# A change to a kernel

A Trainium2 kernel in raw Bass. Each change is traced through the code before it is run; then its result is given, and at the end why.

## The inputs

From the reference program:

~~~python
kernel_name = 'mk_macaron_d1_jaxref_r8_90a7e0'
_drawn_inputs = setup_inputs
def setup_inputs(seed: int=0):
    np.random.seed(seed)
    _w = jnp.asarray
    def _L0_attn_setup():
        import jax, jax.numpy as jnp
        import numpy as np
        N_HEAD = 16
        EPS = 1e-05
        ROPE_BASE = 10000.0
        key = jax.random.key(seed)
        ks = jax.random.split(key, 6)
        B, T, C = (2, 256, 128)
        s = 0.02
        return {'x': jax.random.normal(ks[0], (B, T, C), dtype=jnp.float32), 'wq': jax.random.normal(ks[1], (C, C), dtype=jnp.float32) * s, 'wk': jax.random.normal(ks[2], (C, C), dtype=jnp.float32) * s, 'wv': jax.random.normal(ks[3], (C, C), dtype=jnp.float32) * s, 'wproj': jax.random.normal(ks[4], (C, C), dtype=jnp.float32) * s, 'g_rms': jnp.ones((C // N_HEAD,), dtype=jnp.float32)}
    _L0_attn_in = _L0_attn_setup()
    def _L0_ffn_setup():
        import jax, jax.numpy as jnp
        import numpy as np
        D_MODEL, D_FF, N_EXP = (128, 512, 8)
        key = jax.random.key(seed)
        ks = jax.random.split(key, 8)
        s = lambda fan_in: 1.0 / np.sqrt(fan_in)
        x = jax.random.normal(ks[0], (4, 256, D_MODEL), dtype=jnp.float32)
        Wr = jax.random.uniform(ks[1], (N_EXP, D_MODEL), jnp.float32, -s(D_MODEL), s(D_MODEL))
        br = jax.random.uniform(ks[2], (N_EXP,), jnp.float32, -s(D_MODEL), s(D_MODEL))
        W1 = jax.random.uniform(ks[3], (N_EXP, D_FF, D_MODEL), jnp.float32, -s(D_MODEL), s(D_MODEL))
        b1 = jax.random.uniform(ks[4], (N_EXP, D_FF), jnp.float32, -s(D_MODEL), s(D_MODEL))
        W2 = jax.random.uniform(ks[5], (N_EXP, D_MODEL, D_FF), jnp.float32, -s(D_FF), s(D_FF))
        b2 = jax.random.uniform(ks[6], (N_EXP, D_MODEL), jnp.float32, -s(D_FF), s(D_FF))
        return {'x': x, 'Wr': Wr, 'br': br, 'W1': W1, 'b1': b1, 'W2': W2, 'b2': b2}
    _L0_ffn_in = _L0_ffn_setup()
    _d = {'L0_attn_x': _L0_attn_in['x'], 'L0_attn_wq': _L0_attn_in['wq'], 'L0_attn_wk': _L0_attn_in['wk'], 'L0_attn_wv': _L0_attn_in['wv'], 'L0_attn_wproj': _L0_attn_in['wproj'], 'L0_attn_g_rms': _L0_attn_in['g_rms'], 'L0_ffn_Wr': _L0_ffn_in['Wr'], 'L0_ffn_br': _L0_ffn_in['br'], 'L0_ffn_W1': _L0_ffn_in['W1'], 'L0_ffn_b1': _L0_ffn_in['b1'], 'L0_ffn_W2': _L0_ffn_in['W2'], 'L0_ffn_b2': _L0_ffn_in['b2']}
    _x0 = _d['L0_attn_x']
    _d['L0_attn_x'] = jax.random.normal(jax.random.fold_in(jax.random.key(seed), 1), (16, 256, 128), dtype=_x0.dtype)
    del _x0
    return _d
def setup_inputs(seed=0):
    import zlib
    import numpy as np
    out = dict(_drawn_inputs(seed))
    spreads = {'L0_attn_g_rms': (1.0, 0.6)}
    factors = {'L0_attn_wq': 6.196, 'L0_attn_wk': 8.0, 'L0_attn_wv': 5.443, 'L0_attn_wproj': 5.307}
    for name, (base, spread) in spreads.items():
        noise = np.random.default_rng([zlib.crc32(name.encode()), seed]).standard_normal(out[name].shape)
        drawn = base * np.exp(spread * noise) if base else spread * noise
        out[name] = jnp.asarray(drawn.astype(out[name].dtype))
    for name, factor in factors.items():
        out[name] = (out[name] * factor).astype(out[name].dtype)
    return out
~~~

## The kernel

This version passes the check below. Parts that the changes do not touch are left out, as marked.

~~~python
import concourse.bass as bass
from concourse import mybir
from contextlib import ExitStack
import numpy as np
P = 128
SEQ_TILES = 2
N_SEQ = 16
N_TILES = N_SEQ * SEQ_TILES
T = SEQ_TILES * P
N_HEAD = 16
HD = P // N_HEAD
N_EXP = 8
D_FF = 512
FC = D_FF // P
EPS = 1e-5
S_TILES = N_TILES + N_EXP - 1
N_PAIR = N_TILES // 2
CH = 4
N_CHUNK = N_TILES // CH
GH = 4
# ... lines 21 to 53 left out
CAP = N_TILES * P + P
R_X2 = 15
ROUTE_LOTS = ((0, 18), (18, 26), (26, 32))
# ... lines 57 to 67 left out
FULL = ROUTE_LOTS[1][1] - N_EXP + 1
# ... lines 69 to 73 left out
LAST = {"moments": 4, "variance": 5, "inverse": 6, "logits": 6, "hot": 7, "seen": 8, "rank": 10, "place": 9,
# ... lines 75 to 77 left out
def program(nc, x, wqkvT, wpT, g_rms, wrT, br, w1T, b1, w2T, b2,
            ident, before, ones, expert_rank, tile_start, rope_cos, rope_sin, out):
    F32, F32R, I32, BF16 = mybir.dt.float32, mybir.dt.float32r, mybir.dt.int32, mybir.dt.bfloat16
    ALU, ACT, AX = mybir.AluOpType, mybir.ActivationFunctionType, mybir.AxisListType.X
# ... lines 82 to 90 left out
    with ctx:
        def sb(name, shape, dt=F32):
            return ctx.enter_context(nc.sbuf_tensor(name, shape, dt))
# ... lines 94 to 109 left out
        Unit = sb("Unit", [P, P])
        Wr = sb("Wr", [P, N_EXP])
        Wr32 = sb("Wr32", [P, 32])
# ... lines 113 to 119 stand in the diff
        G8 = sb("G8", [P, HD])
        Cos = sb("Cos", [P, SEQ_TILES, HD])
        Sin = sb("Sin", [P, SEQ_TILES, HD])
# ... lines 123 to 126 left out
        Dm = sb("Dm", [P, N_TILES])
        Var = sb("Var", [P, N_TILES])
        LnVar = sb("LnVar", [P, N_TILES])
# ... lines 130 to 137 stand in the diff
        Pad = sb("Pad", [P, N_EXP])
        PadI = sb("PadI", [P, N_EXP], I32)
        End = sb("End", [P, N_EXP])
# ... lines 141 to 152 left out
        OffF = sb("OffF", [P, S_TILES])
        OffI = sb("OffI", [P, S_TILES], I32)
        Counts = sb("Counts", [P, N_EXP])
# ... lines 156 to 162 stand in the diff
        ModF = sb("ModF", [P, N_TILES], BF16)
        DivF = sb("DivF", [P, N_TILES], BF16)
        Col = sb("Col", [P, P, 2], BF16)
        Tile = sb("Tile", [P, S_TILES, 2], BF16)
        FromEnd = sb("FromEnd", [P, N_TILES], BF16)
        Row = sb("Row", [P, 1])
        AtCol = sb("AtCol", [P, N_PAIR, P, 2], BF16)
# ... lines 170 to 176 stand in the diff
        Xs2 = AtCol[:].rearrange("p b d i -> p (b d i)").bitcast(F32)[:, 0:R_X2 * ROW].rearrange("p (u r) -> p u r", r=ROW)
        Xr = sb("Xr", [P, 2, P])
# ... lines 179 to 198 left out
        Smax = sb("Smax", [P, 2, SEQ_TILES, P])
        NmaxT = sb("NmaxT", [P, 2, T], F32R)
# ... lines 201 to 208 stand in the diff
        route_in = sem("route_in")
        b1_in = sem("b1_in")
# ... lines 211 to 217 left out
        step_done = sem("step_done")
# ... lines 219 to 237 left out
        lot_out = [sem(f"lot_out{i}") for i in range(len(ROUTE_LOTS))]
# ... lines 239 to 245 left out
        totals_ready = sem("totals_ready")
        after_ready = sem("after_ready")
# ... lines 248 to 252 left out
        tok_ps = sem("tok_ps")
        tok_ready = sem("tok_ready")
# ... lines 255 to 292 left out
        exp_ready = sem("exp_ready")
        rden_ready = sem("rden_ready")
# ... lines 295 to 301 stand in the diff
        STATS_AT = {(-3, 1)[c - 2] if c < 4 else 8 * c - 26: c + 2 for c in range(2, N_CHUNK)}
        ROOT_AT = {(-2, 2)[c - 2] if c < 4 else 8 * c - 23: c + 2 for c in range(2, N_CHUNK)}
        POOL_LOTS = 6
        GATHER_AT = {}
        for j in range(GROUPS[1], N_TILES):
            GATHER_AT.setdefault(GATHER_STEP[j - GROUPS[1]], []).append(j)
# ... lines 308 to 314 stand in the diff
        def seq(n, lead):
            b, r = divmod(n + lead, N_GRP)
# ... lines 317 to 337 left out
        use7["rank", len(ROUTE_LOTS) - 1] = len(use7) + 1
        rank_sems = {i: (filled6, emptied6, use6["rank", i]) for i in RANK_AT.values()}
        rank_sems[len(ROUTE_LOTS) - 1] = filled7, emptied7, use7["rank", len(ROUTE_LOTS) - 1]
# ... lines 341 to 358 left out
        def count(first, n, u):
            return len([t for t in range(first, n + 1) if t % R_YS == u])
        @block.sync
        def _(sp):
            for dst, src in ((I, ident), (Wr, wrT)):
                sp.dma_start(dst[:], src).then_inc(turn_in, 16)
# ... lines 365 to 371 stand in the diff
            half = N_EXP * D_FF // 2
            sp.dma_start(W1[:, 0:half], w1T[:, 0:half]).then_inc(w1_in, 16)
            sp.wait_ge(const_done, N_CONST)
# ... lines 375 to 378 left out
            sp.dma_start(B2[:], b2.partition_broadcast(P)).then_inc(b2_in, 16)
            sp.dma_start(W1[:, half:], w1T[:, half:]).then_inc(w1_in, 16)
            for a in (0, half):
                sp.dma_start(W2[:, a:a + half], w2T[:, a:a + half]).then_inc(w2_in, 16)
            def late_loads():
                for dst, src in ((G8, g_rms.partition_broadcast(P)), (Cos, rope_cos), (Sin, rope_sin)):
                    sp.dma_start(dst[:], src).then_inc(rope_in, 16)
                sp.dma_start(Wqkv[:, 0:2 * P], wqkvT[:, 0:2 * P]).then_inc(rope_in, 16)
                sp.dma_start(Wqkv[:, 2 * P + N_EXP:3 * P + N_EXP], wqkvT[:, 2 * P:3 * P]).then_inc(rope_in, 16)
                for g in range(N_GRP):
                    for h in range(GH):
                        at = 2 * GH * HD * (g // 2) + 2 * HD * h + HD * (g % 2)
                        sp.dma_start(Wp[at:at + HD, 0:P], wpT[HD * (GH * g + h):HD * (GH * g + h + 1), :]).then_inc(wp_in, 16)
# ... lines 392 to 403 left out
            def fetch_tile(t):
# ... lines 405 to 407 left out
                first = sp.value_load(OffI[0:1, t:t + 1], min_val=0, max_val=N_EXP * CAP)
                sp.dma_start(Xs2[:, t % R_X2, :], slots[ds(first, P), :]).then_inc(x2_in[t % R_X2], 16)
            sp.wait_ge(offs_ready, 1)
            for i in range(2):
                sp.wait_ge(lot_out[i], 16 * (ROUTE_LOTS[i][1] - ROUTE_LOTS[i][0]))
# ... lines 413 to 415 left out
            for e in range(N_EXP):
                first = sp.value_load(SentI[0:1, e:e + 1], min_val=0, max_val=N_EXP * CAP - P)
                sp.dma_start(slots[ds(first, P), :], Sent[:]).then_inc(sent_out, 16)
            sp.wait_ge(offs_ready, 2)
            sp.wait_ge(sent_out, 16 * (N_EXP + 1))
            sp.wait_ge(lot_out[2], 16 * (ROUTE_LOTS[2][1] - ROUTE_LOTS[2][0]))
# ... lines 422 to 425 left out
        @block.gpsimd
        def _(pool):
# ... lines 428 to 434 stand in the diff
            nc.gpsimd.memset(HL[:, :, :, :, :, 3, :].rearrange("p u q t h d -> p (u q t h) d").bitcast(F32), 0.0).then_inc(const_done, 1)
            nc.gpsimd.memset(Vg[:], 0.0).then_inc(const_done, 1)
            nc.gpsimd.iota(Region[:], [[CAP, N_EXP]], channel_multiplier=0, allow_small_or_imprecise_dtypes=True).then_inc(const_done, 1)
            nc.gpsimd.iota(Id[:], [[P, N_TILES]], channel_multiplier=1).then_inc(const_done, 1)
            nc.gpsimd.memset(Sent[:], 0.0).then_inc(const_done, 1)
            pool.wait_ge(const_done, 12)
            nc.gpsimd.iota(Sent[:, P + 2:P + 3].bitcast(I32), [[0, 1]], base=N_TILES * P, channel_multiplier=0).then_inc(const_done, 1)
            nc.gpsimd.memset(Vg[:].rearrange("p u t k c -> p (u t k) c")[:, :, 0:GH * 32]
# ... lines 443 to 449 stand in the diff
                    pool.wait_ge(y_ready, t - R_XS + 1)
                pool.indirect_dma_start(
                    Xs[:, u, 0:P + 2], None, rows,
                    bass.IndirectOffsetOnAxis(ap=TokI[:, t:t + 1], axis=0),
# ... lines 454 to 457 left out
            def place(i, j):
                if j == ROUTE_LOTS[i][0]:
# ... lines 460 to 477 left out
            def lot_layernorm(i):
# ... lines 479 to 485 left out
                pt(Dm[:, r], St[:, r, 1], St[:, r, 4], ALU.subtract)
# ... lines 487 to 489 left out
                pt(Dm[:, r], Dm[:, r], Dm[:, r], ALU.mult).then_inc(lot_terms, 1)
                ps(Mean[:, r], Mean[:, r], 0.5, None, ALU.mult)
                ps(Var[:, r], Var[:, r], 1.0 / P, EPS, ALU.mult, ALU.add)
                pool.wait_ge(lot_terms, done + 2)
                ps(Dm[:, r], Dm[:, r], 0.25, None, ALU.mult).then_inc(lot_terms, 1)
                pool.wait_ge(lot_terms, done + 3)
                pt(Var[:, r], Var[:, r], Dm[:, r], ALU.add).then_inc(ln_var, 1)
            def rope(b, tt):
# ... lines 498 to 504 left out
                nc.gpsimd.tensor_tensor(Rot[:, u, :, tt, :].rearrange("p q (h d) -> p q h d", d=HD), heads,
                                        RopeA[:, tt].unsqueeze(2).to_broadcast([P, 2, N_HEAD, HD]), ALU.mult)
                half = HD // 2
                swapped = RotB[:, :, tt, :].rearrange("p q (h d) -> p q h d", d=HD)
                for a, c in ((0, half), (half, 0)):
                    last = nc.gpsimd.tensor_tensor(swapped[:, :, :, a:a + half], heads[:, :, :, c:c + half],
                                                   RopeB[:, tt, :, a:a + half].unsqueeze(2).to_broadcast([P, 2, N_HEAD, half]),
                                                   ALU.mult)
                last.then_inc(rot_terms, 1)
                if tt == 1:
                    j = SEQ_TILES * b
                    pool.wait_ge(std_ready, lot(j))
                    nc.gpsimd.tensor_tensor(Lg[:, j:j + SEQ_TILES, :], QkRaw[:, u, :, 2 * P:2 * P + N_EXP],
                                            Std[:, j:j + SEQ_TILES].unsqueeze(2).to_broadcast([P, SEQ_TILES, N_EXP]),
                                            ALU.mult).then_inc(logit_in, 1)
                pool.wait_ge(rot_terms, 2 * b + tt + 1)
                nc.gpsimd.tensor_tensor(Rot[:, u, :, tt, :], Rot[:, u, :, tt, :], RotB[:, :, tt, :], ALU.add).then_inc(rot_ready, 1)
            def split(b):
# ... lines 523 to 536 left out
                for qk, lo in LOW:
                    hl = HL[:, u, qk].rearrange("p t h s d -> p (t h) s d")
                    last = nc.gpsimd.tensor_tensor(hl[:, :, lo, :], Rn[:, u, n * qk:n * qk + n],
                                                   hl[:, :, 0, :].bitcast(F32), ALU.subtract)
                last.then_inc(hl_ready, 1)
            def lot_logits():
                r = slice(*ROUTE_LOTS[0])
                shape = [P, r.stop - r.start, N_EXP]
                pool.wait_ge(ln_rstd, N_LOT + 2)
                nc.gpsimd.tensor_tensor(NegMr[:, r], Mean[:, r], Rstd[:, r], ALU.mult).then_inc(lg_terms, 1)
                pool.wait_ge(emptied7, use7["proj", r.stop // SEQ_TILES - 1])
                nc.gpsimd.tensor_tensor(Lg[:, r], Lg[:, r], Rstd[:, r].unsqueeze(2).to_broadcast(shape), ALU.mult).then_inc(lg_terms, 1)
                pool.wait_ge(lg_terms, 2)
                nc.gpsimd.tensor_scalar(NegMr[:, r], NegMr[:, r], -1.0, None, ALU.mult).then_inc(ln_shift, 1)
                nc.gpsimd.tensor_tensor(Lg[:, r], Lg[:, r], Br[:].unsqueeze(1).to_broadcast(shape), ALU.add).then_inc(lg_ready, 1)
            def step(n):
# ... lines 553 to 562 left out
                if n == POOL_NORM_AT:
                    lot_layernorm(N_LOT + 1)
                if n == POOL_LOGITS_AT:
# ... lines 566 to 574 stand in the diff
                if t + R_XS < S_TILES:
                    gather(t + R_XS)
                for j in EARLY_LOADS.get(t, ()):
# ... lines 578 to 588 left out
            for i in range(2):
                for j in range(*ROUTE_LOTS[i]):
                    place(i, j)
            nc.gpsimd.drain()
            last = list(range(*ROUTE_LOTS[2]))
# ... lines 594 to 599 left out
        def _(pe):
            def turn_chunk(c):
# ... lines 602 to 604 left out
                for u in range(CH):
                    last = nc.tensor.transpose(PS[:, TURN_BANKS[c % len(TURN_BANKS)], u * P:(u + 1) * P], X[:, CH * c + u, :], I[:])
# ... lines 607 to 613 left out
            def turn_logits(r):
                pe.wait_ge(lgT_ready, r + 1)
                for u in range(CH):
                    last = nc.tensor.transpose(PS[:, LG_BANKS[r], u * P:(u + 1) * P], LgT[:, r, u * P:(u + 1) * P], I[:])
# ... lines 618 to 631 stand in the diff
                bank = rank_bank(i)
                pe.wait_ge(emptied, use - 1)
# ... lines 634 to 650 stand in the diff
                def x_transpose(t):
                    n = K0 + t
                    pe.wait_ge(xr_ready, n + 1)
# ... lines 654 to 657 left out
                    nc.tensor.transpose(PS[:, xt_bank(n), 0:P], Xr[:, n % 2, :], I[:]).then_inc(xsT_ps, 1)
# ... lines 659 to 686 left out
                for t in range(S_TILES + 1):
                    if k:
                        for n in DRAIN_FIRST.get(t, ()):
                            step(n)
                        if t == LAST["rank"]:
                            rank(len(ROUTE_LOTS) - 1)
# ... lines 693 to 712 left out
            def fill_const(count):
                for _ in range(count):
                    nc.tensor.matmul(PS[:, 7, :], Col[:, :, 0], Col[:].rearrange("p c i -> p (c i)").unsqueeze(1).to_broadcast([P, 2, 2 * P]),
                                     start=True, stop=True)
# ... lines 717 to 723 left out
            def qk_transpose(m):
                b, g = divmod(m, N_GRP)
                u = b % 2
                heads = slice(GH * g, GH * (g + 1))
# ... lines 728 to 732 left out
                for qk in range(2):
                    for tt in range(SEQ_TILES):
                        v = HL[:, u, qk, tt, heads].bitcast(F32).rearrange("p h s d -> p (h s d)")
                        last = nc.tensor.transpose(PS[:, 7, qk * T + tt * P:qk * T + (tt + 1) * P], v, I[:])
                last.then_inc(filled7, 1)
            def max_scores(m, pair):
# ... lines 739 to 749 left out
                for tt in range(SEQ_TILES):
                    for h in (2 * pair, 2 * pair + 1):
                        rows = slice(32 * h, 32 * h + SPLIT)
# ... lines 753 to 763 left out
            def scores(m):
# ... lines 765 to 769 left out
                for c in range(SEQ_TILES):
                    for h in range(GH):
                        rows = slice(32 * h, 32 * h + SPLIT + 1)
# ... lines 773 to 776 left out
            def values(m):
# ... lines 778 to 783 left out
                for c in range(SEQ_TILES):
                    for h in range(GH):
                        at = (GH * 32 + HD + 1) * g + 32 * h - (HD + 1) * (g % 2)
                        last = nc.tensor.matmul(PS[32 * h:32 * h + 32, 6, 0:T], weights[:, c, at:at + 32], Pt[:, m % 2, h, c, :],
# ... lines 788 to 790 left out
            def y_transpose(b):
                pe.wait_ge(emptied6, use6["yu", 2 * b + 1])
                for tt in range(SEQ_TILES):
                    for p in range(2):
                        at = (2 * tt + p) * P
                        last = nc.tensor.transpose(PS[:, 7, at:at + P], YuT[:, (2 * b + p) % N_GRP, tt * P:(tt + 1) * P], I[:])
                last.then_inc(filled7, 1)
            def turn(n):
# ... lines 799 to 801 left out
                if b >= 0:
                    pe.wait_ge(emptied7, use7["yb", b])
                    for tt in range(SEQ_TILES):
                        last = nc.tensor.transpose(PS[:, 7, tt * P:(tt + 1) * P], Yn[:, tt, :], I[:])
                if c >= 0:
                    pe.wait_ge(xn_seq, c + 1)
                    for tt in range(SEQ_TILES):
                        last = nc.tensor.transpose(PS[:, 7, T + tt * P:T + (tt + 1) * P], XN[:, SEQ_TILES * (c % 2) + tt, :], I[:])
                last.then_inc(filled7, 1)
            def project(b):
                pe.wait_ge(emptied7, use7["turn", N_GRP * b + 7])
                for tt in range(SEQ_TILES):
                    last = nc.tensor.matmul(PS[:, 7, tt * (P + N_EXP):(tt + 1) * (P + N_EXP)], YnT[:, tt * P:(tt + 1) * P], Wp[:],
                                            start=True, stop=True)
                last.then_inc(filled7, 1)
            def wp_turn():
                pe.wait_ge(wp_in, 16 * N_HEAD)
                pe.wait_ge(y_ready, SINGLE)
                nc.tensor.transpose(PS[:, 7, 0:P], Wp[:, 0:P], I[:]).then_inc(wpT_ps, 1)
# ... lines 821 to 857 left out
            pe.wait_ge(const_done, 1)
            fill_const(8)
            pe.wait_ge(turn_in, 16 * 2)
            pe.wait_ge(unit_ready, 1)
            nc.tensor.matmul(PS[:, 5, 0:N_EXP], Unit[:], Wr[:], start=True, stop=True).then_inc(wr_sum, 1)
            for c in range(6):
                turn_chunk(c)
                if c < 4:
                    fill_const(1)
            pe.wait_ge(wr_centred, 1)
            logits(0)
            turn_chunk(6)
# ... lines 870 to 882 stand in the diff
            experts(0)
            pe.wait_ge(y_ready, S_TILES)
# ... lines 885 to 888 left out
        def _(act):
            def copy(dst, src):
                return nc.scalar.activation(dst, src, ACT.Copy)
# ... lines 892 to 905 left out
            def ids():
                act.wait_ge(at_tile, 1)
                act.wait_ge(const_done, N_CONST)
                nc.scalar.activation(Ids[:, :, 1, :, :], AtTile[:], ACT.Copy, scale=Row[:, 0:1]).then_inc(ids_ready, 1)
            def experts(k):
# ... lines 911 to 938 left out
                def run():
                    x_evacuate(0)
                    for t in range(S_TILES):
                        if k:
                            for n in DRAIN_FIRST.get(t, ()):
                                step(n)
                            if t == LAST["inverse"]:
                                inverse_deviation(N_LOT + len(ROUTE_LOTS))
# ... lines 947 to 1071 left out
        def _(dve):
            def link(ins):
                links[0] += 1
                ins.then_inc(step_done, 1)
                dve.wait_ge(step_done, links[0])
            links = [0]
            tt_, ts_ = nc.vector.tensor_tensor, nc.vector.tensor_scalar
# ... lines 1079 to 1091 left out
            def variance(i):
# ... lines 1093 to 1097 left out
                ts_(Var[:, r], Var[:, r], 1.0 / P, EPS, ALU.mult, ALU.add).then_inc(ln_var, 1)
# ... lines 1099 to 1101 left out
            def row_shift(i):
                r = slice(*ROUTE_LOTS[i - 1]) if i else slice(0, N_TILES)
                dve.wait_ge(ln_rstd, N_LOT + 1 + i if i else 1)
                nc.vector.scalar_tensor_tensor(out=NegMr[:, r], in0=Mean[:, r], scalar=-1.0, in1=Rstd[:, r],
                                               op0=ALU.mult, op1=ALU.mult).then_inc(ln_shift, 1)
# ... lines 1107 to 1117 left out
            def pick(r):
# ... lines 1119 to 1122 left out
                link(tt_(Hot[:, r], ranks, over_experts(Mx[:, r]), ALU.is_equal))
            def seen(r):
                for e in range(N_EXP):
                    last = nc.vector.tensor_tensor_scan(Seen[:, r, e], OneCol[:, r], Hot[:, r, e], 0.0, ALU.mult, ALU.add)
                return last
            def slot_numbers(r, groups=()):
                shape = [P, r.stop - r.start, N_EXP]
                if groups:
                    a, b, c = groups
                    for k, (lo, hi) in enumerate(((0, a), (a, b), (b, c))):
                        last = tt_(Place[:, lo:hi], Seen[:, lo:hi], Bases[:, k].unsqueeze(1).to_broadcast([P, hi - lo, N_EXP]), ALU.add)
# ... lines 1134 to 1136 left out
                    link(tt_(Far, Place[:, b:c], Limit[:].unsqueeze(1).to_broadcast(far), ALU.is_ge))
                    tt_(Lg[:, a:c], Lg[:, a:c], Jump[:, 0].unsqueeze(1).to_broadcast(past), ALU.mult)
                    link(tt_(Far, Far, Jump[:, 1].unsqueeze(1).to_broadcast(far), ALU.mult))
                    link(tt_(Place[:, a:c], Place[:, a:c], Lg[:, a:c], ALU.add))
                    link(tt_(Place[:, b:c], Place[:, b:c], Far, ALU.add))
                else:
                    link(tt_(Place[:, r], Seen[:, r], Base[:].unsqueeze(1).to_broadcast(shape), ALU.add))
                link(tt_(Place[:, r], Place[:, r], Hot[:, r], ALU.mult))
                link(nc.vector.tensor_reduce(SlotF[:, r], Place[:, r], AX, ALU.add))
                return nc.vector.tensor_copy(SlotI[:, r], SlotF[:, r])
            def whole_tiles(counts, up):
                shift = P.bit_length() - 1
                link(ts_(PadI[:], counts, float(P - 1 if up else 0), None, ALU.add))
                link(ts_(PadI[:], PadI[:], shift, shift, ALU.logical_shift_right, ALU.logical_shift_left))
                link(nc.vector.tensor_copy(Pad[:], PadI[:]))
            def ends():
                link(nc.vector.tensor_tensor_scan(End[:], OneCol[:, 0:N_EXP], Pad[:], 0.0, ALU.mult, ALU.add))
            def tile_experts(a, b, into):
# ... lines 1155 to 1157 left out
                link(nc.vector.tensor_reduce(ExpF[:, a:b], ExpC[:, a:b], AX, ALU.add))
                return ts_(into[:, a:b], ExpF[:, a:b], float(N_EXP - 1), None, ALU.min)
            def tile_offsets(a, b):
                shape = [P, b - a, N_EXP]
                link(tt_(ExpC[:, a:b], ExpC[:, a:b], Gap[:].unsqueeze(1).to_broadcast(shape), ALU.mult))
                link(nc.vector.tensor_reduce(OffF[:, a:b], ExpC[:, a:b], AX, ALU.add))
                link(tt_(OffF[:, a:b], OffF[:, a:b], Start[:, 0:b - a], ALU.add))
            def lot_logits(i):
                r = slice(*ROUTE_LOTS[i])
# ... lines 1167 to 1169 left out
            def lot_seen(i):
                a, b = ROUTE_LOTS[i]
                link(seen(slice(a, b)))
                if i == 0:
                    run = nc.vector.tensor_copy(Run[:, 0, :], Seen[:, b - 1, :])
                else:
                    run = tt_(Run[:, i, :], Run[:, i - 1, :], Seen[:, b - 1, :], ALU.add)
                run.then_inc(totals_ready, 1)
            def lot_take(i):
# ... lines 1179 to 1181 left out
                if i == len(ROUTE_LOTS) - 1:
# ... lines 1183 to 1187 left out
            def lot_place(i):
                filled, emptied, use = rank_sems[i]
                dve.wait_ge(emptied, use)
                slot_numbers(slice(*ROUTE_LOTS[i])).then_inc(lot_ready, 1)
            def full_table():
                whole_tiles(Counts[:], False)
                ends()
                link(ts_(Gap[:], Pad[:], -1.0, float(CAP), ALU.mult, ALU.add))
# ... lines 1196 to 1199 left out
                link(ts_(End[:], End[:], float(FULL * P), None, ALU.min))
                nc.vector.tensor_copy(Done[:, 0:1], End[:, 0:1])
                link(tt_(Done[:, 1:N_EXP], End[:, 1:N_EXP], End[:, 0:N_EXP - 1], ALU.subtract))
            def rest_ends():
                whole_tiles(Counts[:], True)
                link(tt_(Pad[:], Pad[:], Done[:, 0:N_EXP], ALU.subtract))
                ends()
            def rest_gaps():
                link(tt_(Gap[:], Done[:, 1:N_EXP + 1], Done[:, 0:N_EXP], ALU.subtract))
                link(tt_(Gap[:], Gap[:], Pad[:], ALU.subtract))
                link(ts_(Gap[:], Gap[:], float(CAP), None, ALU.add))
            def rest_experts():
                tile_experts(FULL, S_TILES, Exp2I).then_inc(slots_ready, 1)
            def rest_offsets():
                dve.wait_ge(slots_ready, 3)
                tile_offsets(FULL, S_TILES)
                ts_(OffI[:, FULL:S_TILES], OffF[:, FULL:S_TILES], Done[:, 0:1], float(N_EXP * CAP), ALU.add, ALU.min)\
                    .then_inc(offs_ready, 1)
            def route():
                every = slice(0, N_TILES)
                for r in range(2):
                    half = slice(r * N_TILES // 2, (r + 1) * N_TILES // 2)
                    dve.wait_ge(logits_ps, r + 1)
                    last = tt_(Lg[:, half].rearrange("p (i u) e -> p u i e", u=CH),
# ... lines 1224 to 1235 stand in the diff
                link(ts_(PadsI[:], PadsI[:], shift, shift, ALU.logical_shift_right, ALU.logical_shift_left))
                link(nc.vector.tensor_copy(Ends[:], PadsI[:]))
                nc.vector.tensor_copy(Pads[:, 0], Ends[:, 0])
                link(tt_(Pads[:, 1:3], Ends[:, 1:3], Ends[:, 0:2], ALU.subtract))
                link(nc.vector.tensor_tensor_scan(Ends[:].rearrange("p k e -> p (k e)"), OneCol[:, 0:3 * N_EXP],
                                                  Pads[:].rearrange("p k e -> p (k e)"), 0.0, ALU.mult, ALU.add))
                nc.vector.scalar_tensor_tensor(out=Base[:], in0=Ends[:, 0], scalar=-1.0, in1=Pads[:, 0],
                                               op0=ALU.add, op1=ALU.subtract)
                tt_(Jump[:], Ends[:, 1:3], Pads[:, 1:3], ALU.subtract)
# ... lines 1245 to 1247 left out
                link(tt_(Jump[:], Jump[:], Ends[:, 0:2], ALU.subtract))
                link(slot_numbers(every, GROUPS))
                ts_(Mod[:], SlotI[:], P - 1, None, ALU.bitwise_and)
                link(ts_(Div[:], SlotI[:], P.bit_length() - 1, None, ALU.logical_shift_right))
                nc.vector.tensor_copy(ModF[:], Mod[:])
                dve.wait_ge(const_done, N_CONST)
                link(nc.vector.tensor_copy(DivF[:], Div[:]))
                def pairs(v):
                    return v.rearrange("p (b i) -> p b i", i=2).unsqueeze(2)
                wide = [P, N_PAIR, S_TILES, 2]
# ... lines 1258 to 1276 stand in the diff
                dve.wait_ge(b1_ready, 1)
                dve.wait_ge(b2_in, 16)
                ts_(B2[:], B2[:], 0.5, None, ALU.mult).then_inc(b2_ready, 1)
                dve.wait_ge(b2_ready, 1)
            def experts(k):
                K0 = k * S_TILES
                def scale(t):
# ... lines 1284 to 1288 left out
                    ts_(Xr[:, n % 2, :], xs[:, u, 0:P], xs[:, u, P:P + 1], xs[:, u, P + 1:P + 2],
                        ALU.mult, ALU.add).then_inc(xr_ready, 1)
# ... lines 1291 to 1299 left out
                def relu(t):
# ... lines 1301 to 1305 left out
                    for c in range(2, FC):
                        last = ts_(HsT[:, n % 2, c, :], PS[:, h_bank(n) + 1, (c - 2) * P:(c - 1) * P],
                                   Bs[:, n % 2, c:c + 1], 0.0, ALU.add, ALU.max)
                    last.then_inc(hB_ready, 1)
                def output(t):
# ... lines 1311 to 1319 left out
                    nc.vector.scalar_tensor_tensor(out=Ys[:, n % R_YS, :], in0=PS[:, y_bank(n), 0:P], scalar=0.5, in1=xs,
                                                   op0=ALU.mult, op1=ALU.add).then_inc(y_ready, 1)
# ... lines 1322 to 1357 left out
            def rope_tables():
                half = HD // 2
                dve.wait_ge(rope_in, 16 * 5)
                for qk in range(2):
                    scale = HD ** -0.5 if qk == 0 else 1.0
                    for a, c in ((0, half), (half, 0)):
                        wide = [P, SEQ_TILES, half]
                        g_same = G8[:, a:a + half].unsqueeze(1).to_broadcast(wide)
                        g_swap = G8[:, c:c + half].unsqueeze(1).to_broadcast(wide)
                        nc.vector.scalar_tensor_tensor(out=RopeA[:, :, qk, a:a + half], in0=Cos[:, :, a:a + half],
                                                       scalar=scale, in1=g_same, op0=ALU.mult, op1=ALU.mult)
                        last = nc.vector.scalar_tensor_tensor(out=RopeB[:, :, qk, a:a + half], in0=Sin[:, :, a:a + half],
                                                              scalar=scale, in1=g_swap, op0=ALU.mult, op1=ALU.mult)
# ... lines 1371 to 1380 left out
            def sums(b):
# ... lines 1382 to 1385 left out
                nc.vector.tensor_reduce(Ss[:, u], Sq[:, u].rearrange("p q t (h d) -> p (q t h) d", d=HD),
                                        AX, ALU.add).then_inc(ss_sum, 1)
                dve.wait_ge(ss_sum, b + 1)
                ts_(Ss[:, u], Ss[:, u], 1.0 / HD, EPS, ALU.mult, ALU.add).then_inc(ss_ready, 1)
            def normalise(b):
# ... lines 1391 to 1396 left out
                tt_(Rn[:, u], Rot[:, u].rearrange("p q t (h d) -> p (q t h) d", d=HD),
                    Rr[:, u].unsqueeze(2).to_broadcast([P, n, HD]), ALU.mult).then_inc(rn_ready, 1)
# ... lines 1399 to 1405 left out
            def maxima(m, pair):
# ... lines 1407 to 1410 left out
                at = 64 * pair + g
                nc.vector.tensor_reduce(Smax[:, b % 2, :, at:at + 33:32].rearrange("p t h -> p h t"),
                                        PS[:, max_bank(m, pair):max_bank(m, pair) + 2, :].rearrange("p h (t s) -> p h t s", s=T),
                                        AX, ALU.max).then_inc(smax_ready, 1)
            def y_normalise(b):
# ... lines 1416 to 1421 left out
                tt_(Yn[:].rearrange("p t (n j d) -> p (t n) j d", j=2, d=HD), yb[:, :, :, 0:HD],
                    Rden[:].unsqueeze(3).to_broadcast([P, SEQ_TILES * N_HEAD // 2, 2, HD]), ALU.mult)\
                    .then_inc(emptied7, 1)
            def residual(b):
# ... lines 1426 to 1433 left out
                stats(slice(SEQ_TILES * b, SEQ_TILES * b + SEQ_TILES), stats_done)
            def step(n):
# ... lines 1436 to 1464 left out
                if n in HOT_AT:
                    if HOT_AT[n] == 0:
                        dve.wait_ge(lg_ready, 1)
                    one_hot(slice(*ROUTE_LOTS[HOT_AT[n]]))
                if n in PICK_AT:
                    pick(slice(*ROUTE_LOTS[PICK_AT[n]]))
# ... lines 1471 to 1474 left out
            def last_lot(t):
                i = len(ROUTE_LOTS) - 1
                r = slice(*ROUTE_LOTS[i])
# ... lines 1478 to 1485 left out
                if t == LAST["seen"]:
# ... lines 1487 to 1502 left out
            dve.wait_ge(turn_in, 16 * 2)
            dve.wait_ge(wr_sum, 1)
            nc.vector.scalar_tensor_tensor(out=Wr32[:, 0:N_EXP], in0=PS[:, 5, 0:N_EXP], scalar=-1.0 / P, in1=Wr[:],
                                           op0=ALU.mult, op1=ALU.add).then_inc(wr_centred, 1)
# ... lines 1507 to 1515 stand in the diff
            route()
            experts(0)
# ... lines 1518 to 1521 left out
def kernel(**inputs):
# ... lines 1523 to 1534 left out
    arrays = {
# ... lines 1536 to 1540 left out
        "br": lay(a["br"]),
# ... lines 1542 to 1546 left out
        "before": (row[:, None] < row[None, :]).astype(np.float32),
        "ones": np.ones((P, P), np.float32),
# ... lines 1549 to 1559 left out
~~~

## The check

Each version is built for the chip and then run in the instruction-level simulator with its race detector on. The run must end, and the outputs must be finite and agree with the reference within bounds. A version can fail by a data race, a semaphore race, a deadlock, NaN or inf, wrong values, a read of memory that it has not written, or a refusal by the build. The simulator fills memory that was never written with NaN and refuses most reads of bytes that still belong to an earlier tile. The race detector takes semaphore waits and drains, with what follows from them, as order. Queue order serves between TensorE's matmuls and transposes, except in the row-tile case below; on another engine it does not order a compute instruction's write after an earlier compute instruction's read, whatever the distance. It also counts as data races, when nothing orders them, two engines on one PSUM bank and 32-partition quadrant, reads included; two matmuls from different row tiles of one tiling mode into one bank and quadrant; and two Pool instructions in which different Q7 cores both read or both write the same 16 partitions, the cores being counted from each operand's start partition. A wait on an engine's compute instruction covers its earlier compute instructions. Most reads of SBUF or PSUM bytes last written under another tensor's name are refused, padding included.

## Change 1, to the kernel above

~~~diff
--- before.py
+++ after.py
@@ -113,7 +113,10 @@
         Br = sb("Br", [P, N_EXP])
         I = sb("I", [P, P])
         Before = sb("Before", [P, P])
-        Ones = sb("Ones", [P, P])
+        Ahead = sb("Ahead", [P, P], BF16)
+        Ones = sb("Ones", [P, P], BF16)
+        Ranks32 = sb("Ranks32", [P, 2, S_TILES], BF16)
+        Fresh = sb("Fresh", [P, N_EXP, N_TILES], BF16)
         Rank = sb("Rank", [P, N_EXP])
         Start = sb("Start", [P, S_TILES])
         Region = sb("Region", [P, N_EXP])
@@ -130,8 +133,9 @@
         Std = sb("Std", [P, N_TILES])
         XnT = sb("XnT", [P, 2, T])
         Lg = sb("Lg", [P, N_TILES, N_EXP])
-        Hot = sb("Hot", [P, N_TILES, N_EXP])
-        Seen = sb("Seen", [P, N_TILES, N_EXP])
+        HotE = sb("HotE", [P, N_EXP, N_TILES])
+        SeenE = sb("SeenE", [P, N_EXP, N_TILES], BF16)
+        Hot, Seen = (e_major[:].rearrange("p e j -> p j e") for e_major in (HotE, SeenE))
         Mx = sb("Mx", [P, N_TILES])
         OneCol = sb("OneCol", [P, N_TILES])
         Base = sb("Base", [P, N_EXP])
@@ -156,7 +160,7 @@
         SentI = sb("SentI", [P, N_EXP], I32)
         Gap = sb("Gap", [P, N_EXP])
         Done = sb("Done", [P, N_EXP + 1])
-        Run = sb("Run", [P, len(ROUTE_LOTS), N_EXP])
+        Run = sb("Run", [P, len(ROUTE_LOTS), N_EXP], BF16)
         Place = sb("Place", [P, N_TILES, N_EXP])
         Mod = sb("Mod", [P, N_TILES], I32)
         Div = sb("Div", [P, N_TILES], I32)
@@ -170,7 +174,6 @@
         AtTile = sb("AtTile", [P, N_PAIR, S_TILES, 2], BF16)
         ExpC2 = AtTile[:].rearrange("p b t i -> p (b t i)")[:, 0:S_TILES * 3 * N_EXP].rearrange("p (t x) -> p t x", x=3 * N_EXP)
         Ids = sb("Ids", [P, N_PAIR, 2, S_TILES, 2], BF16)
-        TokLo = sb("TokLo", [P, S_TILES])
         TokF = sb("TokF", [P, S_TILES])
         TokI = sb("TokI", [P, S_TILES], I32)
         Xs = sb("Xs", [P, R_XS, ROW])
@@ -201,8 +204,9 @@
         YuT = sb("YuT", [P, N_GRP, T])
         Rden = sb("Rden", [P, SEQ_TILES * N_HEAD // 2, 2])
         Yn = sb("Yn", [P, SEQ_TILES, P])
-        Far, After = Yn[:, 0, :].rearrange("p (j e) -> p j e", e=N_EXP), Yn[:, 1, :]
+        Far, After = Yn[:, 0, :].rearrange("p (j e) -> p j e", e=N_EXP), Yn[:, 1, 0:P // 2].bitcast(BF16)
         YnT = sb("YnT", [P, T])
+        NotBefore = YnT[:, 0:P]
         PS = pb("PS", [P, 8, 512])
         x_in = [sem(f"x_in{c}") for c in range(N_CHUNK)]
         turn_in = sem("turn_in")
@@ -295,7 +299,7 @@
         const_done = sem("const_done")
         block = ctx.enter_context(nc.Block())
         N_ALL = N_SEQ * N_GRP
-        N_CONST = 16
+        N_CONST = 21
         END = N_ALL + 5
         LOT = [None, slice(0, 2), slice(2, CH)] + [slice(CH * c, CH * c + CH) for c in range(1, N_CHUNK)]
         LN = [slice(0, N_TILES)] + LOT[1:] + [slice(a, b) for a, b in ROUTE_LOTS]
@@ -308,7 +312,7 @@
         def lot(j):
             return 1 if j < 2 else 2 + j // CH if j >= CH else 2
         TURN_BANKS, LGT_BANKS, LG_BANKS = (0, 1, 4), (2, 3), (6, 5)
-        COL_TILES = N_TILES // 2
+        COL_TILES = N_TILES // 4
         HIGH, LOW = ((0, slice(0, 3, 2)), (1, slice(0, 2))), ((0, 1), (1, 2))
         def group(m):
             return 0 <= m < N_ALL
@@ -365,7 +369,7 @@
             for c in range(N_CHUNK):
                 a, b = c * CH, (c + 1) * CH
                 sp.dma_start(X[:, a:b, :], x_tiles[:, a:b, :]).then_inc(x_in[c], 16)
-            for dst, src in ((Ones, ones), (Br, br.partition_broadcast(P)), (Before, before),
+            for dst, src in ((Before, before), (Br, br.partition_broadcast(P)),
                              (Rank, expert_rank), (Start, tile_start.rearrange("a t -> (a t)").partition_broadcast(P))):
                 sp.dma_start(dst[:], src).then_inc(route_in, 16)
             sp.dma_start(B1rows[:], b1.rearrange("(r p) -> r p", p=P)).then_inc(b1_in, 16)
@@ -428,7 +432,7 @@
             nc.gpsimd.iota(Col[:], [[1, P], [0, 2]], channel_multiplier=0, allow_small_or_imprecise_dtypes=True).then_inc(const_done, 1)
             nc.gpsimd.iota(Tile[:], [[1, S_TILES], [0, 2]], channel_multiplier=0, allow_small_or_imprecise_dtypes=True).then_inc(const_done, 1)
             nc.gpsimd.memset(XX[:, :, ROW:ROW_STEP], 0.0).then_inc(const_done, 1)
-            nc.gpsimd.iota(FromEnd[:], [[-1, N_TILES]], base=N_TILES, channel_multiplier=0, allow_small_or_imprecise_dtypes=True).then_inc(const_done, 1)
+            nc.gpsimd.iota(FromEnd[:], [[P, N_TILES]], base=-N_TILES * P, channel_multiplier=0, allow_small_or_imprecise_dtypes=True).then_inc(const_done, 1)
             nc.gpsimd.iota(Row[:], [[0, 1]], channel_multiplier=1, allow_small_or_imprecise_dtypes=True).then_inc(const_done, 1)
             nc.gpsimd.memset(Xs[:], 0.0).then_inc(const_done, 1)
             nc.gpsimd.memset(Smax[:], 0.0).then_inc(const_done, 1)
@@ -443,7 +447,19 @@
                              .rearrange("p n (h r) -> p n h r", r=32)[:, :, :, HD:HD + 1], 1.0).then_inc(const_done, 1)
             nc.gpsimd.memset(Zero[:], 0.0).then_inc(const_done, 1)
             nc.gpsimd.memset(HL[:, :, 1, :, :, 3, 0:1].rearrange("p u t h d -> p u (t h) d").bitcast(F32), 1.0).then_inc(const_done, 1)
+            nc.gpsimd.memset(Ones[:], 1.0).then_inc(const_done, 1)
+            nc.gpsimd.memset(Ranks32[:, 0, :], float(N_TILES)).then_inc(const_done, 1)
+            nc.gpsimd.memset(Ranks32[:, 1, :], 0.0).then_inc(const_done, 1)
+            nc.gpsimd.memset(Fresh[:], 1.0).then_inc(const_done, 1)
+            pool.wait_ge(const_done, N_CONST - 1)
+            nc.gpsimd.memset(Fresh[:, :, 0:1], 0.0).then_inc(const_done, 1)
             pool.wait_ge(const_done, N_CONST)
+            pool.wait_ge(route_in, 16 * 4)
+            pool.wait_ge(turn_in, 16 * 2)
+            nc.gpsimd.tensor_scalar(NotBefore, Before[:], -1.0, 1.0, ALU.mult, ALU.add).then_inc(after_ready, 1)
+            nc.gpsimd.tensor_copy(Ahead[:], Before[:]).then_inc(after_ready, 1)
+            pool.wait_ge(after_ready, 1)
+            nc.gpsimd.tensor_tensor(After, NotBefore, I[:], ALU.subtract).then_inc(after_ready, 1)
             def gather(t):
                 u = t % R_XS
                 if t >= R_XS:
@@ -566,9 +582,9 @@
                     lot_logits()
                 if n == DRAIN_AT:
                     nc.gpsimd.drain()
-            pool.wait_ge(tok_ready, 1)
             for c in range(N_CHUNK):
                 pool.wait_ge(rows_out[c], 16)
+            pool.wait_ge(tok_ready, 1)
             for t in range(R_XS):
                 gather(t)
             for t in range(S_TILES):
@@ -618,14 +634,14 @@
                 last.then_inc(logits_ps, 1)
             def totals():
                 pe.wait_ge(totals_ready, 1)
-                pe.wait_ge(after_ready, 1)
+                pe.wait_ge(after_ready, 3)
                 first, second, every = (Seen[:, j - 1, :] for j in GROUPS)
                 nc.tensor.matmul(PS[:, 3, 0:2 * N_EXP], Ones[:], Seen[:, GROUPS[0] - 1:GROUPS[1]:GROUPS[1] - GROUPS[0], :], start=True, stop=True)
                 nc.tensor.matmul(PS[:, 3, 2 * N_EXP:3 * N_EXP], Ones[:], every, start=True, stop=True)
-                nc.tensor.matmul(PS[:, 3, 3 * N_EXP:4 * N_EXP], Before[:], first, start=True, stop=True)
+                nc.tensor.matmul(PS[:, 3, 3 * N_EXP:4 * N_EXP], Ahead[:], first, start=True, stop=True)
                 for at, ahead, own in ((4, first, second), (5, second, every)):
                     nc.tensor.matmul(PS[:, 3, at * N_EXP:(at + 1) * N_EXP], After, ahead, start=True, stop=False)
-                    last = nc.tensor.matmul(PS[:, 3, at * N_EXP:(at + 1) * N_EXP], Before[:], own, start=False, stop=True)
+                    last = nc.tensor.matmul(PS[:, 3, at * N_EXP:(at + 1) * N_EXP], Ahead[:], own, start=False, stop=True)
                 last.then_inc(counts_ps, 1)
             def rank(i):
                 filled, emptied, use = rank_sems[i]
@@ -634,17 +650,18 @@
                 pe.wait_ge(totals_ready, i + 2)
                 if i:
                     nc.tensor.matmul(PS[:, bank, 0:N_EXP], Ones[:], Run[:, i - 1, :], start=True, stop=False)
-                last = nc.tensor.matmul(PS[:, bank, 0:N_EXP], Before[:], Seen[:, ROUTE_LOTS[i][1] - 1, :], start=(i == 0), stop=True)
+                last = nc.tensor.matmul(PS[:, bank, 0:N_EXP], Ahead[:], Seen[:, ROUTE_LOTS[i][1] - 1, :], start=(i == 0), stop=True)
                 last = nc.tensor.matmul(PS[:, bank, N_EXP:2 * N_EXP], Ones[:], Run[:, i, :], start=True, stop=True)
                 last.then_inc(filled, 1)
             def invert():
+                nc.tensor.matmul(PS[:, 3, 0:2 * S_TILES], Ones[:], Ranks32[:].rearrange("p a t -> p (a t)"), start=True, stop=False)
                 pe.wait_ge(ids_ready, 2)
                 for j in range(N_TILES):
                     if j % COL_TILES == 0:
                         pe.wait_ge(at_col, j // COL_TILES + 1)
                     last = nc.tensor.matmul(PS[:, 3, 0:2 * S_TILES], AtCol[:, j // 2, :, j % 2],
                                             Ids[:, j // 2, :, :, j % 2].rearrange("p a t -> p (a t)"),
-                                            start=(j == 0), stop=(j == N_TILES - 1))
+                                            start=False, stop=(j == N_TILES - 1))
                 last.then_inc(tok_ps, 1)
             def experts(k):
                 K0 = k * S_TILES
@@ -870,13 +887,13 @@
             turn_chunk(7)
             turn_logits(0)
             logits(1)
-            pe.wait_ge(route_in, 16 * 5)
+            pe.wait_ge(route_in, 16 * 4)
             pe.wait_ge(b1_in, 16)
             nc.tensor.transpose(PS[:, 4, 0:N_EXP * FC], B1rows[:], I[0:N_EXP * FC, 0:N_EXP * FC]).then_inc(b1_ps, 1)
             turn_logits(1)
             fill_const(14)
             totals()
-            fill_const(22)
+            fill_const(36)
             invert()
             fill_const(18)
             pe.wait_ge(w2_in, 16 * 2)
@@ -1224,12 +1241,14 @@
                                PS[:, LG_BANKS[r], :].rearrange("p (u i x) -> p u i x", u=CH, i=CH)[:, :, :, 0:N_EXP],
                                Rstd[:, half].rearrange("p (i u) -> p u i", u=CH).unsqueeze(3).to_broadcast([P, CH, CH, N_EXP]),
                                ALU.mult)
-                dve.wait_ge(route_in, 16 * 5)
+                dve.wait_ge(route_in, 16 * 4)
                 link(last)
                 link(tt_(Lg[:], Lg[:], Br[:].unsqueeze(1).to_broadcast([P, N_TILES, N_EXP]), ALU.add))
                 one_hot(every)
                 pick(every)
-                seen(every).then_inc(totals_ready, 1)
+                dve.wait_ge(const_done, N_CONST)
+                nc.vector.tensor_tensor_scan(SeenE[:].rearrange("p e j -> p (e j)"), Fresh[:].rearrange("p e j -> p (e j)"),
+                                             HotE[:].rearrange("p e j -> p (e j)"), 0.0, ALU.mult, ALU.add).then_inc(totals_ready, 1)
                 dve.wait_ge(counts_ps, 1)
                 shift = P.bit_length() - 1
                 link(ts_(PadsI[:].rearrange("p k e -> p (k e)"), PS[:, 3, 0:3 * N_EXP], float(P - 1), None, ALU.add))
@@ -1258,19 +1277,17 @@
                 tt_(AtTile[:], Tile[:].unsqueeze(1).to_broadcast(wide), pairs(DivF[:]).to_broadcast(wide), ALU.is_equal).then_inc(at_tile, 1)
                 dve.wait_ge(at_tile, 1)
                 tt_(Ids[:, :, 0, :, :], AtTile[:], pairs(FromEnd[:]).to_broadcast(wide), ALU.mult).then_inc(ids_ready, 1)
-                half = [P, N_PAIR // 2, P, 2]
-                for b in (slice(0, N_PAIR // 2), slice(N_PAIR // 2, N_PAIR)):
+                half = [P, COL_TILES // 2, P, 2]
+                for b in (slice(c, c + COL_TILES // 2) for c in range(0, N_PAIR, COL_TILES // 2)):
                     tt_(AtCol[:, b], Col[:].unsqueeze(1).to_broadcast(half),
                         pairs(ModF[:])[:, b].to_broadcast(half), ALU.is_equal).then_inc(at_col, 1)
+                dve.wait_ge(tok_ps, 1)
+                link(nc.vector.tensor_reduce(TokF[:], PS[:, 3, 0:2 * S_TILES].rearrange("p (a t) -> p t a", a=2), AX, ALU.add))
+                nc.vector.tensor_copy(TokI[:], TokF[:]).then_inc(tok_ready, 1)
                 wide = [P, S_TILES, len(GROUPS) * N_EXP]
                 dve.wait_ge(ids_ready, 2)
                 link(tt_(ExpC2, Ends[:].rearrange("p k e -> p (k e)").unsqueeze(1).to_broadcast(wide),
                          Start[:].unsqueeze(2).to_broadcast(wide), ALU.is_le))
-                dve.wait_ge(tok_ps, 1)
-                link(nc.vector.tensor_copy(TokLo[:], PS[:, 3, S_TILES:2 * S_TILES]))
-                link(nc.vector.scalar_tensor_tensor(out=TokF[:], in0=PS[:, 3, 0:S_TILES], scalar=-float(P), in1=TokLo[:],
-                                                    op0=ALU.mult, op1=ALU.add))
-                ts_(TokI[:], TokF[:], float(N_TILES * P), None, ALU.add).then_inc(tok_ready, 1)
                 link(nc.vector.tensor_reduce(ExpF[:], ExpC2, AX, ALU.add))
                 link(nc.vector.tensor_copy(ExpI[:], ExpF[:]))
                 ts_(ExpI[:], ExpI[:], N_EXP - 1, None, ALU.bitwise_and).then_inc(slots_ready, 1)
@@ -1507,9 +1524,6 @@
             for c in range(N_CHUNK):
                 dve.wait_ge(x_in[c], 16)
                 stats(slice(CH * c, CH * c + CH), stats_done)
-            dve.wait_ge(route_in, 16 * 5)
-            link(tt_(After, Ones[:], Before[:], ALU.subtract))
-            tt_(After, After, I[:], ALU.subtract).then_inc(after_ready, 1)
             layernorm(0)
             row_shift(0)
             nc.vector.tensor_copy(WrC, Wr32[:, 0:N_EXP]).then_inc(wr_centred, 1)
~~~

### Trace

1. Inventory, in diff order.
   - `Ones` becomes BF16; `Ahead`, `Ranks32` and `Fresh` are new BF16 buffers.
   - `Hot` and `Seen` become views of expert-major `HotE` (F32) and `SeenE` (BF16).
   - `Run` becomes BF16; `TokLo` is removed.
   - `After` becomes 128 BF16 columns in half of `Yn[:, 1]`; `NotBefore` is `YnT[:, 0:P]`.
   - `N_CONST` goes 16 to 21; `COL_TILES` goes 16 to 8.
   - SP: the `Ones` load goes, leaving four `route_in` loads.
   - Pool: `FromEnd` becomes 128(j-32); five memsets are added, then `NotBefore`, `Ahead` and `After` with `after_ready`; the `tok_ready` wait moves behind `rows_out`.
   - PE: `totals` waits `after_ready` 3; `totals` and `rank` use `Ahead`; `invert` gains a first matmul into bank 3 ahead of its waits; `route_in` is waited at 64; filler goes 22 to 36.
   - DVE: one scan replaces eight; `AtCol` is built in four parts; token numbers come from a reduce, ahead of `ExpC2`; building `After` is gone.

2. Space. Changes per partition: `Ahead` +256, `Ones` -256, `Ranks32` +156, `Fresh` +512, `SeenE` -512, `Run` -48, `TokLo` -156. The net is -48 bytes, so space is no concern.

3. Does `const_done` reach 21? Printed increments: Col, Tile, XX, FromEnd, Row, Xs, Smax make 7. HL, Vg, Region, Id, Sent make 12, matching `pool.wait_ge(const_done, 12)`. The Sent iota, Vg ones, Zero and HL ones make 16. `Ones`, two halves of `Ranks32` and `Fresh` make 20, and the `Fresh` column makes 21. `pool.wait_ge(const_done, N_CONST - 1)` stands between the two overlapping `Fresh` writes, so they are ordered.

4. Can the new Pool waits deadlock? Pool waits `route_in` 64 and `turn_in` 32. SP issues I, Wr and the four route loads before `sp.wait_ge(const_done, N_CONST)`, and 21 is reached before Pool waits on `route_in`. There is no cycle. The four loads give 4*16 = 64, the full count, which is what the Trainium skill's DMA page requires before data is certain to have landed.

5. Who writes `After` and `Ahead` before PE reads them? Pool writes `NotBefore` = 1 - Before (count 1) and `Ahead` (count 2). It waits for 1, which its own first instruction supplies, then writes `After` (count 3). With Before = (p < q), `After` is (p > q), all 0 or 1 and exact in BF16. `pe.wait_ge(after_ready, 3)` covers all three. It also covers the earlier `Ones`, `Ranks32` and `Fresh` writes, on which Pool itself waited. The bytes of `NotBefore` carry the name `YnT`, written just before they are read.

6. Does the single scan give the same counts? The flattened row has 256 entries, e-major. At e=0, j=0 the factor is 0, so the state is Hot. At e=3, j=0 it is 0 again and the state restarts. At e=7, j=31 it is the expert's total. Counts stay at or below 32, exact in BF16, and `Run` is also at most 32. `dve.wait_ge(const_done, N_CONST)` covers `Fresh`, and the `link` in `pick` covers `HotE`. `Ones` × `Seen`, `Ahead` × `Seen` and `After` × `Seen` all pair BF16 operands. Whether the builder has a rule about a BF16 scan output is not shown.

7. Are the token numbers right? The first matmul in `invert` gives 128*32 = 4096 in the 39 columns of a=0 and 0 in the columns of a=1. A token at tile j, row p adds 128(j-32) and p, so the reduce gives 128j + p. An empty slot gives 4096 = `N_TILES * P`, as the removed arithmetic did. All BF16 values are 5-bit multiples of 128 or at most 127, hence exact.

8. Do the four `AtCol` parts match? Slices start at pairs 0, 4, 8, 12. PE at j=0 waits `at_col` 1 and reads pairs 0..3; at j=8 it waits 2; at j=24 it waits 4 and reads pairs 12..15. The counts agree.

9. What orders the moved first matmul of `invert` against earlier users of bank 3? It writes `PS[:, 3, 0:2 * S_TILES]`, columns 0..77 on all partitions. `totals` wrote columns 0..47 of the same bank for DVE, ending with `last.then_inc(counts_ps, 1)`. DVE then runs `dve.wait_ge(counts_ps, 1)` and reads `PS[:, 3, 0:3 * N_EXP]`, columns 0..23, into `PadsI`. The PE body after `totals()` is `fill_const(36)`, then `invert()`.

10. Does anything on PE wait for that DVE read? `fill_const` is printed whole: matmuls into bank 7, no wait. In `invert` the `Ones` × `Ranks32` matmul precedes `pe.wait_ge(ids_ready, 2)` and the `at_col` wait. Before the change every write of `invert` followed those two waits. DVE increments `at_col`, and one of the two `ids_ready`, only after `PadsI` and the slot numbers, so they covered the read. The new matmul has lost both.

11. Could an earlier wait cover it? The last PE waits before it are `totals_ready` 1 and `after_ready` 3. DVE raises the first before its read, and Pool raises the second without depending on that read. So no chain leads from DVE's read to the matmul. The 36 filler matmuls only spend time; they make no semaphore edge. The Trainium skill's PSUM page says to guard by bank and quadrant: a TensorE write and a VectorE read there together raise a collision. Here even the columns overlap, 0..23 inside 0..77, and `start=True` overwrites them with 4096.

12. Remaining places. `ExpC2` overlays `AtTile`; `dve.wait_ge(ids_ready, 2)` still precedes it, so ACT's read is done. DVE's reduce of bank 3 waits `tok_ps`. Pool needs both `rows_out` and `tok_ready` before `gather`, so their order does not matter. Lines 1245 to 1247 are left out and not needed.

13. Weighing. Counts, arithmetic, operand types and new producers hold. One fault stands: the seeding matmul writes bank 3 with no wait behind DVE's read of the counts there. The missing edge is independent of timing, so the detector should report it even if the filler keeps the values intact. A build refusal over the BF16 scan is a lesser possibility. The forecast is a data race on PSUM bank 3.

Verdict before the run: it fails with a data race (chance of passing: 4 in 100).

### Result

The version failed with a data race.

~~~text
PsumBankConflict: PSUM bank conflict (core 0): PE WRITE(PS) and the earlier DVE READ(PS) both use PSUM bank 3, partitions 0-31, and nothing orders them: the earlier instruction is DVE instruction #64 and engine PE is only synchronized with DVE instructions through #54.
Prior Instruction I-11892 : DVE TensorTensor wait:S[step_done]>=17 out=[dt.float32@Bases_set:[[24, 128], [1, 24]]] in=[dt.float32@PS_set+1560:[[4096, 128], [1, 24]], dt.float32@Base_set:[[8, 128], [0, 3], [1, 8]]] op=AluOpType.add 
Current Instruction I-2169 :  PE Matmult out=[dt.float32@PS_set+1536:[[4096, 128], [1, 78]]] in=[dt.bfloat16@Ranks32_set:[[78, 128], [1, 78]], dt.bfloat16@Ones_set:[[128, 128], [1, 128]]] start_tensor_calc=True stop_tensor_calc=False tile_size=(128, 128) tile_position=(0, 0) 
~~~

## Trying a fix

Steps 9 to 11 found this. The PE write at PS_set+1536, 78 columns, is the `Ranks32` seed. DVE #64 is the companion count read, PS_set+1560, columns 24 to 47 into `Bases`; PE is synchronized only through #54. The seed needs the `ids_ready` wait ahead of it.

~~~diff
--- before.py
+++ after.py
@@ -655,6 +655,6 @@
                 last.then_inc(filled, 1)
             def invert():
+                pe.wait_ge(ids_ready, 2)
                 nc.tensor.matmul(PS[:, 3, 0:2 * S_TILES], Ones[:], Ranks32[:].rearrange("p a t -> p (a t)"), start=True, stop=False)
-                pe.wait_ge(ids_ready, 2)
                 for j in range(N_TILES):
                     if j % COL_TILES == 0:
~~~

A count of 2 on `ids_ready` needs both the ACT and the DVE half of `Ids`, and the DVE half comes after both reads of the counts in bank 3. The seed then follows those reads and still opens the accumulation with `start=True`. No semaphore count and no byte of space changes, and the wait depends on nothing from the seed, so no cycle arises. The remaining risk is another race that this one hid, perhaps in a left-out line. Chance of passing: 88 in 100.

The patched version passed the check.

The pass confirms that the `ids_ready` wait orders the seeding matmul after the DVE reads of bank 3, and that no other fault the check can see was hidden; the patched version was not run on a chip. The patch cures the fault. It gives up only the seed's early start, ahead of the `Ids` work; the rest of the change stays. The printed code shows no other place to mend.

## Why change 1 failed

The deciding rule stands in the check and in the Trainium skill's PSUM page: two engines on one bank and quadrant must be ordered, reads included. Before the change no matmul of `invert` preceded `pe.wait_ge(ids_ready, 2)`, and that wait protected the reads of the counts.

On a chip the hazard is real: overlap would collide, and an early overwrite would spoil counts. The fillers probably let DVE finish first, but that is only timing.

The trace in hindsight. The forecast was right. Steps 9 to 11 decided it, and they hold. The recounts hold too: net -48 bytes, `const_done` 21, four `at_col` parts.

Step 9 followed only the `PadsI` read. The read that the message names is not on a printed line and is likely among those that step 12 set aside as "left out and not needed". The same missing wait covers both.

The failing run already shows that the version builds, so step 6's doubt about a BF16 scan output closes for the builder. The trace named no second fault, and the patched version's pass shows none that the check can see.

To carry over. When a seeding matmul is put ahead of an accumulation loop's waits, check whether those waits also held back the write until another engine had read the bank's previous contents. Filler matmuls give no order.
